# A change to a kernel

A Trainium2 kernel in raw Bass. Each change is traced through the code before it is run; then its result is given, and at the end why.

## The inputs

From the reference program:

~~~python
kernel_name = 'mk_xattn_ffn_d1_seqx_r4_fa3e8d'
~~~

The reference program's inputs, by name, type and shape:

~~~text
x: float32 [8, 256, 512]
fside_S2_0: float32 [256]
ctx_2048: float32 [8, 256, 512]
L0_xattn_k: float32 [32, 512]
L0_ffn_gate_w: float32 [8, 512]
L0_ffn_shared_wg: float32 [704, 512]
L0_ffn_shared_wu: float32 [704, 512]
L0_ffn_shared_wd: float32 [512, 704]
L0_ffn_exp_wg: float32 [8, 352, 512]
L0_ffn_exp_wu: float32 [8, 352, 512]
L0_ffn_exp_wd: float32 [8, 512, 352]
~~~

## The kernel

This version passes the check below. Parts that the changes do not touch are left out, as marked.

~~~python
from contextlib import ExitStack
import concourse.bass as bass
from concourse import mybir
ALU = mybir.AluOpType
ACT = mybir.ActivationFunctionType
AX_X = mybir.AxisListType.X
F32 = mybir.dt.float32
F16 = mybir.dt.float16
I32 = mybir.dt.int32
U32 = mybir.dt.uint32
P = 128
B, S, L = 8, 256, 512
NH = 8
H = S // NH
LB = L // P
HG = 8
G = H // HG
RG = HG * NH
TG = B * RG
Q = TG // P
T = B * S
COLS = B * NH * NH
E = 8
FF = 352
FK = -(-FF // P)
SFF = 704
SM = -(-SFF // P)
HALF = SFF % P
SH_GU = LB * 2 * SFF
SH_W = SH_GU + SM * L
SH_PIECE = 1024
SH_PIECES = -(-SH_W // SH_PIECE)
EX_W = 2 * LB * FF + FK * L
EX_PARTS = 4
EX_PIECE = EX_W // EX_PARTS
TILES = 2 * T // P + E - 1
EROWS = T + P
TROWS = E * EROWS + P
RING = 4
EPS = 1e-5
ROUTE_SCALE = 2.5
WS = 256.0
SLOTS = -(-TILES // RING) * RING
CONST_W = 4 * P + 20 + SLOTS + Q + 1
KREV = L + P
SPLITS = 3
DVE_LOWS = tuple(range(0, H, 2))
def xattn_moe(nc, x, ctx, ctx_hidden, skip, krev, gate_w, shared_w, expert_w, consts, table0, zeros, out):
    split_filters = nc.dram_tensor("split_filters", [H, 2 * KREV], F16).ap()
# ... lines 50 to 53 left out
    pair_rows = nc.dram_tensor("pair_rows", [TROWS, 2 * L], F16).ap()
    table = nc.dram_tensor("pair_table", [TROWS, 2], I32).ap()
    with ExitStack() as stack:
        def sb(name, shape, dt):
            return stack.enter_context(nc.sbuf_tensor(name, shape, dt))
        def sem(name):
            return stack.enter_context(nc.semaphore(name))
        ps = stack.enter_context(nc.psum_tensor("banks", [P, 8, 512], F32))
        arena = sb("arena", [P, E * EX_W], F32)
        place = [0]
        def carve(words):
            place[0] += words
            return arena[:, place[0] - words:place[0]]
# ... lines 67 to 99 left out
        def raw_piece(e, c):
            if isinstance(e, int) and 1 <= e <= 2:
                return arena[:, early[e] + c * EX_PIECE:early[e] + (c + 1) * EX_PIECE]
            return stage[c]
        kept = [b.bitcast(F16).rearrange("p (q t l) -> p q t l", q=Q, t=2)
                for b in (stages[:, 0:Q * L], stages[:, 0:Q * L], ctx_tok.rearrange("p q l -> p (q l)"),
                          normed.rearrange("p q l -> p (q l)"))]
        def feed(g, q):
            return normed[:, q, :] if g < G - 1 else skipped[q % 2][:]
        con = sb("con", [P, CONST_W], F32)
        ident, block8, before, ones = (con[:, i * P:(i + 1) * P] for i in range(4))
# ... lines 111 to 113 left out
        tile_no = con[0:1, 4 * P + 20:4 * P + 20 + SLOTS]
# ... lines 115 to 149 left out
        t_start = mixT[0:1, EX_PIECE + 2 * SLOTS * E:EX_PIECE + 2 * SLOTS * E + SLOTS]
        t_exp = sb("t_exp", [1, SLOTS], F32)
        t_row = sb("t_row", [1, SLOTS], F32)
        tile_row = sb("tile_row", [1, SLOTS], I32)
        tile_w = sb("tile_w", [1, SLOTS], I32)
        tile_need = sb("tile_need", [1, SLOTS], I32)
        ids = [sb(f"ids{i}", [P, 2], I32) for i in range(RING)]
        xg = [normed[:, i, :].bitcast(F16).rearrange("p (a t) -> p a t", t=P) for i in range(RING)]
        yg = [x_tok[0][:, i, :] for i in range(RING)]
        hgh = xfh[:, 2, 0:FK * P]
# ... lines 160 to 177 left out
        pairs_stored = sem("pairs_stored")
        ids_in = [sem(f"ids_in{i}") for i in range(RING)]
        rows_in = [sem(f"rows_in{i}") for i in range(RING)]
        added = sem("added")
        kv_ready = sem("kv_ready")
        kvh_ready = sem("kvh_ready")
        kvl_by_dve = sem("kvl_by_dve")
# ... lines 185 to 200 left out
        xf_ready = sem("xf_ready")
        xf_high = sem("xf_high")
        xf_low = sem("xf_low")
# ... lines 204 to 222 left out
        tiles_ready = sem("tiles_ready")
        dve_step = sem("dve_step")
        pool_passed = sem("pool_passed")
# ... lines 226 to 235 left out
        GATE, UP = bank[4], bank[5]
# ... lines 237 to 256 left out
        def turn_bank(name, g, k):
            n = sum(len(list(turns_of(*w))) for w in turn_order[:turn_order.index((name, g))])
            return bank[6 + (n + k) % 2]
        def toeplitz(s, part, d):
            return filt[s % 2][:, part * L + d * P:part * L + (d + 1) * P]
        def low_done(s):
            on_dve = sum(1 for i in DVE_LOWS if i <= s)
            return (kvl_by_dve, on_dve) if s in DVE_LOWS else (kvl_by_pool, s + 1 - on_dve)
        def heads(v):
            return v.rearrange("p (a r) -> p a r", r=RG)
        def shared_width(i):
            return min(SH_PIECE, SH_W - i * SH_PIECE) if isinstance(i, int) else SH_PIECE
        def shared_piece(i, down, gate_up):
            down_pieces = d_n // SH_PIECE
            if isinstance(i, int) and i < down_pieces:
                return down[:, i * SH_PIECE:(i + 1) * SH_PIECE]
            return gate_up[:, bass.ds((i - down_pieces) * SH_PIECE, shared_width(i))]
        def down_bank(g, q):
            return bank[4 + (q if isinstance(g, int) and g == G - 1 else q % 2)]
        def half_tile(m):
            return isinstance(m, int) and m == 0
# ... lines 278 to 285 left out
        def _(sp):
            def load_filter(s):
                if s > 0:
                    sp.wait_ge(filt_ready, s)
                sp.dma_start(filt_raw.rearrange("p (t l) -> p t l", t=2), filters[s]).then_inc(filt_in, 16)
            def load_rows(dst, src, done):
                for b2 in range(2):
                    sp.dma_start(dst[b2 * RG:(b2 + 1) * RG, :, :],
                                 src.rearrange("(q t) r l -> t r q l", t=2)[b2]).then_inc(done, 16)
            def load_context(g):
                sp.wait_ge(skip_done, Q * g)
                load_rows(ctx_tok, ctx_rows[g], ctx_in[g])
            def load_hidden(g):
                sp.dma_start(cT[g % 2], ctx_hidden[g]).then_inc(cT_in[g], 16)
            def store(dst, src, done):
                for b2 in range(2):
                    sp.dma_start(dst.rearrange("(q t) r l -> t r q l", t=2)[b2],
                                 src[b2 * RG:(b2 + 1) * RG, :, :]).then_inc(done, 16)
            def load_shared(i, par):
                sp.dma_start(stage[par][:, 0:SH_PIECE], shared_w[:, bass.ds(i * SH_PIECE, SH_PIECE)]
                             ).then_inc(stage_in[par], 16)
            def next_shared(i, par):
                sp.wait_ge(shared_l, i - 1)
                load_shared(i, par)
            def load_piece(e, c):
                done = early_in[e - 1][c] if isinstance(e, int) and 1 <= e <= 2 else stage_in[c]
                sp.dma_start(raw_piece(e, c), expert_w[bass.ds(e, 1), :, c * EX_PIECE:(c + 1) * EX_PIECE]
                             .rearrange("e p n -> (e p) n")).then_inc(done, 16)
            def load_expert(e, *parts):
                before = 0 if isinstance(e, int) and e == 3 else e - 1
                for c in parts or range(EX_PARTS):
                    sp.wait_ge(piece_l, before * EX_PARTS + c + 1)
                    load_piece(e, c)
            def turn_rows(g):
                if g > 0:
                    sp.wait_ge(gu_ready, SM * g)
                for q in range(Q):
                    sp.wait_ge(xf_low, Q * g + q + 1)
                    sp.dma_start(xf[:, :, :, q * P:(q + 1) * P].rearrange("p t a c -> p (t a) c"),
                                 kept[g][:, q].rearrange("p t l -> p (t l)"), transpose=True).then_inc(xf_in, 16)
# ... lines 326 to 390 left out
            load_expert(E - 3)
            def load_tile(t, slot):
                r = sp.value_load(tile_row[0:1, bass.ds(t, 1)], min_val=0, max_val=TROWS - P)
                sp.dma_start(xg[slot], pair_rows[bass.ds(r, P), :], transpose=True).then_inc(rows_in[slot], 16)
                sp.dma_start(ids[slot][:], table[bass.ds(r, P), :]).then_inc(ids_in[slot], 16)
            sp.wait_ge(tiles_ready, 1)
            sp.wait_ge(pads_sent, 16 * E)
            sp.wait_ge(rows_sent, 16 * 2 * Q * G)
# ... lines 399 to 405 left out
            store(out_rows[G - 1], x_tok[(G - 1) % 3], base_stored)
            with sp.Fori(0, TILES // RING - 1) as j:
                for u in range(RING):
                    sp.wait_ge(added, 16 * (j * RING + u + 1))
                    load_tile(RING + j * RING + u, u)
            for t in range(TILES // RING * RING, TILES):
                sp.wait_ge(added, 16 * (t - RING + 1))
                load_tile(t, t % RING)
            sp.wait_ge(base_stored, 32 * G)
            sp.wait_ge(init_done, 48)
            sp.wait_ge(added, 16 * TILES)
        @block.gpsimd
        def _(pool):
            def outer(s):
                g, h = divmod(s, HG)
                v = heads(vT[g % 2])[:, :, h * NH:(h + 1) * NH]
                c = heads(cT[g % 2])[:, :, h * NH:(h + 1) * NH]
                shape = [P, LB * B, NH, NH]
                if s >= 2:
                    pool.wait_ge(*low_done(s - 2))
                nc.gpsimd.tensor_tensor(kv[s % 2].rearrange("p (a j i) -> p a j i", i=NH, j=NH),
                                        v[:, :, None, :].to_broadcast(shape), c[:, :, :, None].to_broadcast(shape),
                                        ALU.mult).then_inc(kv_ready, 1)
            def low_parts(s):
                if s not in DVE_LOWS:
                    pool.wait_ge(kvh_ready, s + 1)
                    nc.gpsimd.tensor_tensor(kvl[s % SPLITS], kv[s % 2], kvh[s % SPLITS], ALU.subtract
                                            ).then_inc(kvl_by_pool, 1)
            def filter_low():
                pool.wait_ge(filt_split_h, 2)
                nc.gpsimd.tensor_tensor(filt_split[:, KREV:2 * KREV], filt_all, filt_split[:, 0:KREV], ALU.subtract
                                        ).then_inc(filt_split_l, 1)
            def inverse_root(n):
                pool.wait_ge(var_ready, n + 1)
                nc.gpsimd.tensor_tensor(rstd[:], var_eps[:], minus_half, ALU.pow).then_inc(rstd_ready, 1)
            def place(q, k):
                return bass.IndirectOffsetOnAxis(ap=row[:, q, k:k + 1], axis=0)
            def send_rows(g):
                pool.wait_ge(pair_ready, g + 1)
                pool.wait_ge(xf_low, Q * (g + 1))
                for q in range(Q):
                    for k in range(2):
                        nc.gpsimd.indirect_dma_start(out=pair_rows, out_offset=place(q, k), in_=kept[g][:, q].rearrange("p t l -> p (t l)"),
                                                     in_offset=None).then_inc(rows_sent, 16)
            def send_pads():
                for e in range(E):
                    behind = bass.IndirectOffsetOnAxis(ap=pad_row[:, e:e + 1], axis=0)
                    nc.gpsimd.indirect_dma_start(out=pair_rows, out_offset=behind, in_=kept[G - 1][:, 0].rearrange("p t l -> p (t l)"),
                                                 in_offset=None).then_inc(pads_sent, 16)
            def send_pairs():
                for q in range(Q):
                    for k in range(2):
                        nc.gpsimd.indirect_dma_start(out=table, out_offset=place(q, k), in_=pair[:, q, k, :],
                                                     in_offset=None).then_inc(pairs_stored, 16)
            def piece(i, par):
                width = shared_width(i)
                pool.wait_ge(piece_h, i + 1)
                nc.gpsimd.tensor_tensor(shared_piece(i, d_l, gu_l), stage[par][:, 0:width], shared_piece(i, d_h, gu_h),
                                        ALU.subtract).then_inc(shared_l, 1)
            filter_low()
            pool.wait_ge(const_in, 16)
            inverse_root(0)
            pool.wait_ge(tokT_done, Q)
            pool.wait_ge(cT_in[0], 16)
            outer(0)
            outer(1)
            inverse_root(1)
            for g in range(G):
                s0 = g * HG
                for h in range(HG):
                    low_parts(s0 + h)
                    if h == HG - 2 and g < G - 1:
                        pool.wait_ge(tokT_done, Q * (g + 2))
                        pool.wait_ge(cT_in[g + 1], 16)
                    if s0 + h + 2 < H:
                        outer(s0 + h + 2)
                    if g == 0:
                        piece(h, h % 2)
                    elif h == 0 and g >= 2:
                        send_pairs()
                    elif h == 1:
                        inverse_root(2 * g)
                    elif h == HG - 3 and g < G - 1:
                        inverse_root(2 * g + 1)
                if g == 0:
                    piece(8, 0)
                    pool.wait_ge(init_done, 48)
                else:
                    send_rows(g - 1)
            send_pairs()
            inverse_root(2 * G - 1)
            send_rows(G - 1)
            send_pads()
            send_pairs()
            def add_tile(t, slot):
                pool.wait_ge(r_y, t + 1)
                if not isinstance(t, int) or t > 0:
                    pool.wait_ge(added, 16 * t)
                pool.sem_inc(pool_passed, 1)
                pool.wait_ge(base_stored, 32 * G)
                nc.gpsimd.indirect_dma_start(
                    out=out, out_offset=bass.IndirectOffsetOnAxis(ap=ids[slot][:, 0:1], axis=0),
                    in_=yg[slot], in_offset=None, compute_op=ALU.add).then_inc(added, 16)
            add_tile(0, 0)
            with pool.Fori(0, (TILES - 3) // RING) as j:
                for u in range(1, RING + 1):
                    add_tile(RING * j + u, u % RING)
            for t in range(TILES - 2, TILES):
                add_tile(t, t % RING)
        @block.tensor
        def _(pe):
            turn = [0]
            def take():
                k = turn[0]
                turn[0] += 1
                if k >= 2:
                    pe.wait_ge(*turn_read[k - 2])
                return bank[6 + k % 2]
            def split_products(dst, w, x, n, first=0, end=None):
                for k in range(first, end or n):
                    (wh, wl), (xh, xl) = w(k), x(k)
                    nc.tensor.matmul(dst, wh, xh, start=(k == 0), stop=False)
                    nc.tensor.matmul(dst, wh, xl, start=False, stop=False)
                    last = nc.tensor.matmul(dst, wl, xh, start=False, stop=(k == n - 1))
                return last
            def convolve(s, blocks=range(LB)):
                if blocks[0] == 0:
                    pe.wait_ge(*low_done(s))
                    pe.wait_ge(filt_ready, s + 1)
                high, low = kvh[s % SPLITS], kvl[s % SPLITS]
                for n in blocks:
                    if s > 0:
                        pe.wait_ge(prod_done, LB * s - LB + 1 + n)
                    last = split_products(
                        bank[n], lambda m: (toeplitz(s, 0, n - m), toeplitz(s, 1, n - m)),
                        lambda m: (high[:, m * COLS:(m + 1) * COLS], low[:, m * COLS:(m + 1) * COLS]), n + 1)
                    last.then_inc(conv_ready, 1)
            def transpose_tile(dst, src, done):
                for lb in range(LB):
                    last = nc.tensor.transpose(dst[:, lb * P:(lb + 1) * P], src(lb), ident)
                last.then_inc(done, 1)
            def prepare(g):
                for q in range(Q):
                    t = take()
                    pe.wait_ge(v_ready, Q * g + q + 1)
                    transpose_tile(t, lambda lb: normed[:, q, lb * P:(lb + 1) * P], tokT_ready)
            def skip_sum(g, q):
                t = take()
                pe.wait_ge(skip_ready, Q * g + q + 1)
                nc.tensor.matmul(t, block8, skipped[q % 2][:], start=True, stop=True).then_inc(skipsum_ready, 1)
            def mix_out(g, tiles=range(Q)):
                pe.wait_ge(mix_done, HG * (g + 1))
                for q in tiles:
                    transpose_tile(take(), lambda lb: mixT[:, lb * TG + q * P:lb * TG + (q + 1) * P], outT_ready)
            def logits(g):
                t = take()
                pe.wait_ge(xf_in, 16 * Q * (g + 1))
                pe.wait_ge(gate_split_l, 1)
                for q in range(Q):
                    last = split_products(
                        t[:, q * E:(q + 1) * E],
                        lambda lb: (xfh[:, lb, q * P:(q + 1) * P], xfl[:, lb, q * P:(q + 1) * P]),
                        lambda lb: (gate_h[:, lb * E:(lb + 1) * E], gate_l[:, lb * E:(lb + 1) * E]), LB)
                last.then_inc(logit_ready, 1)
            def ranks(g):
                t = take()
                pe.wait_ge(picked_ready, g + 1)
                nc.tensor.matmul(t[:, 0:(Q + 1) * E], before16, picked[:].rearrange("p q e -> p (q e)"), start=True, stop=False)
                for k in range(Q):
                    last = nc.tensor.matmul(t[:, (k + 1) * E:(Q + 1) * E].rearrange("p (q e) -> p q e", e=E), ones16,
                                            picked[:, k:k + 1, :].to_broadcast([P, Q - k, E]), start=False,
                                            stop=(k == Q - 1))
                last.then_inc(rank_ready, 1)
            def gate_up(g, m, banks=(GATE, UP), ahead=0):
                pe.wait_ge(hm_done, SM * g + m + 1 - ahead)
                if g > 0:
                    pe.wait_ge(base_ready, Q * g)
                for half, dst in enumerate(banks[0:1] if half_tile(m) else banks):
                    def weights(lb):
                        c = bass.ds(lb * 2 * SFF + half * (SFF - HALF) + m * P, P)
                        return gu_h[:, c], gu_l[:, c]
                    last = split_products(dst, weights, lambda lb: (xfh[:, lb, :], xfl[:, lb, :]), LB)
                last.then_inc(gu_ready, 1)
# ... lines 589 to 622 left out
            for g in range(1, G):
# ... lines 624 to 630 left out
                if g == 1:
                    pe.wait_ge(shared_l, SH_PIECES)
                convolve(s0 + 2)
                convolve(s0 + 3, range(0, LB - 1))
                logits(g - 1)
                gate_up(g - 1, 0)
                convolve(s0 + 3, range(LB - 1, LB))
                gate_up(g - 1, 1)
                convolve(s0 + 4)
                ranks(g - 1)
                gate_up(g - 1, 2)
                if g < G - 1:
                    prepare(g + 1)
                for h in range(5, HG):
                    convolve(s0 + h)
                    if g < G - 1 and h >= HG - 2:
# ... lines 647 to 656 left out
            def weights_of(t):
                return pe.value_load(tile_w[0:1, bass.ds(t, 1)], min_val=0, max_val=(E - 1) * 2 * EX_W)
            def need_of(t):
                return pe.value_load(tile_need[0:1, t:t + 1], min_val=EX_PARTS, max_val=E * EX_PARTS)
# ... lines 661 to 673 left out
            def tile_gate_up(t, slot, n, w):
                pe.wait_ge(rows_in[slot], 16 * n)
                for half in range(2):
                    last = split_products(
                        bank[half][:, 0:FF],
                        lambda lb: (xg[slot][:, lb, :], xg[slot][:, LB + lb, :]),
                        lambda lb: (experts[:, bass.ds(w + (half * LB + lb) * FF, FF)],
                                    experts[:, bass.ds(w + EX_W + (half * LB + lb) * FF, FF)]), LB)
                    last.then_inc((r_gate, r_gu)[half], 1)
            def tile_hidden(t):
                pe.wait_ge(r_hm, t + 1)
                for k in range(FK):
                    c = min(k * P, FF - P)
                    last = nc.tensor.transpose(bank[3][:, k * P:(k + 1) * P], hm[:, c:c + P], ident)
                last.then_inc(r_hT, 1)
# ... lines 689 to 727 left out
        def _(act):
            def turn_filter(s):
                act.wait_ge(filt_in, 16 * (s + 1))
                if s >= 2:
                    act.wait_ge(conv_ready, LB * (s - 1))
                back = bass.AP(filt_raw.tensor, filt_raw.offset + L - 1, [filt_raw.ap[0], [L, 2], [-1, L]])
                nc.scalar.activation(filt[s % 2].rearrange("p (t l) -> p t l", t=2), back, ACT.Copy
                                     ).then_inc(filt_ready, 1)
            def high_parts(s):
                act.wait_ge(kv_ready, s + 1)
                if s >= SPLITS:
                    act.wait_ge(conv_ready, LB * (s - SPLITS + 1))
                nc.scalar.activation(kvh[s % SPLITS], kv[s % 2], ACT.Copy).then_inc(kvh_ready, 1)
            def next_parts(s):
                if s < H:
                    turn_filter(s)
                if s + 1 < H:
                    high_parts(s + 1)
            def layer_norm(src, done):
                for q in range(Q):
                    nc.scalar.activation(normed[:, q, :], src[:, q, :], ACT.Identity, bias=shift[:, q:q + 1],
                                         scale=rstd[:, q:q + 1]).then_inc(done, 1)
            def values(g):
                act.wait_ge(v_shift_ready, g + 1)
                if g == 1:
                    act.wait_ge(skip_ready, Q)
                if g >= 2:
                    act.wait_ge(xf_low, Q * (g - 1))
                layer_norm(x_tok[g % 3], v_ready)
            def turned(g):
                if g >= 2:
                    act.wait_ge(mix_done, HG * (g - 1))
                for q in range(Q):
                    act.wait_ge(tokT_ready, Q * g + q + 1)
                    nc.scalar.copy(vT[g % 2].rearrange("p (a t) -> p a t", a=LB)[:, :, q * P:(q + 1) * P],
                                   turn_bank("prep", g, q).rearrange("p (a t) -> p a t", a=LB)
                                   ).then_inc(tokT_done, 1)
            def feed_norm(g):
# ... lines 766 to 772 left out
                for q in range(Q):
                    if g == G - 1 and q >= 2:
                        act.wait_ge(xf_low, Q * g + q - 1)
                    x, by = x_tok[g % 3][:, q, :], dict(bias=shift[:, q:q + 1], scale=rstd[:, q:q + 1])
                    nc.scalar.activation(feed(g, q), x, ACT.Identity, **by).then_inc(xf_ready, 1)
                    nc.scalar.activation(kept[g][:, q, 0, :], x, ACT.Identity, **by).then_inc(xf_high, 1)
            def scores(g):
                act.wait_ge(logit_ready, g + 1)
                nc.scalar.activation(score[:], turn_bank("xf", g, 0)[:, 0:Q * E].rearrange("p (q e) -> p q e", e=E),
                                     ACT.Sigmoid, scale=1 / WS).then_inc(score_ready, 1)
            def gated(g, m, gate=GATE):
                act.wait_ge(gu_ready, SM * g + m + 1)
                p = slice(0, HALF if half_tile(m) else P)
                nc.scalar.activation(silu[p, :], gate[p, :], ACT.Silu, scale=1 / WS).then_inc(silu_ready, 1)
                act.wait_ge(hm_done, SM * g + m + 2)
                if g > 0:
                    act.wait_ge(down_ready, Q * g)
                nc.scalar.copy(hTh[p, bass.ds(m, 1), :].rearrange("p o t -> p (o t)"), hm[p, :]).then_inc(hh_ready, 1)
            def expert(e, *parts):
                for c in parts or range(EX_PARTS):
                    high = experts[:, e * (2 * EX_W) + c * EX_PIECE:e * (2 * EX_W) + (c + 1) * EX_PIECE]
                    if 2 <= e <= 3 and c == 0:
                        act.wait_ge(piece_l, EX_PARTS * e)
                    if e == 4 and c == 0:
                        act.wait_ge(rows_sent, 16 * 2 * Q * (G - 1))
                    if 1 <= e <= 2:
                        act.wait_ge(early_in[e - 1][c], 16)
                    else:
                        shared = len(range(c, SH_PIECES, 2)) if c < 2 else 0
                        act.wait_ge(stage_in[c], 16 * (shared + max(e - 1, 1)))
                    nc.scalar.activation(high, raw_piece(e, c), ACT.Copy, scale=WS).then_inc(piece_h, 1)
            def shared(i, par, n):
                act.wait_ge(stage_in[par], 16 * n)
                raw = stage[par][:, 0:shared_width(i)]
                nc.scalar.activation(shared_piece(i, d_h, gu_h), raw, ACT.Copy, scale=WS)
                nc.scalar.activation(raw, raw, ACT.Copy, scale=WS).then_inc(piece_h, 1)
# ... lines 809 to 813 left out
            turn_filter(0)
            high_parts(0)
            high_parts(1)
            act.wait_ge(small_in, 32)
            nc.scalar.activation(gate_h[:], gate_raw[:], ACT.Copy, scale=WS).then_inc(gate_split_h, 1)
            for g in range(G):
                s0 = g * HG
                for h in range(1, HG + 1):
                    if g == G - 1 and h == HG:
                        break
                    next_parts(s0 + h)
                    if g == 0:
                        shared(h - 1, (h - 1) % 2, (h - 1) // 2 + 1)
                        if h == 2:
                            values(1)
                        elif h == 5:
                            turned(1)
# ... lines 831 to 835 left out
                    elif h == 3:
                        scores(g - 1)
                        gated(g - 1, 0)
                    else:
                        gated(g - 1, h - 3)
                    if g < G - 1 and h == 4:
                        values(g + 1)
                    elif g < G - 1 and h == 5:
                        turned(g + 1)
                if g == 0:
                    shared(8, 0, 5)
            act.wait_ge(mix_done, H)
            expert(0, 0)
            gated(G - 2, SM - 1)
# ... lines 850 to 863 left out
            def tile_silu(t):
                act.wait_ge(r_gate, t + 1)
                nc.scalar.activation(silu[:, 0:FF], bank[0][:, 0:FF], ACT.Silu, scale=1 / WS).then_inc(r_silu, 1)
            def tile_out(t, slot, n):
                act.wait_ge(ids_in[slot], 16 * n)
                act.wait_ge(r_down, t + 1)
                if not isinstance(t, int) or t >= RING:
                    act.wait_ge(added, 16 * (t - RING + 1))
                nc.scalar.activation(yg[slot], bank[4], ACT.Copy, scale=ids[slot][:, 1:2].bitcast(F32)
                                     ).then_inc(r_y, 1)
            def tile_hidden_high(t):
                act.wait_ge(r_hT, t + 1)
                nc.scalar.copy(hgh, bank[3][:, 0:FK * P]).then_inc(r_hh, 1)
# ... lines 877 to 899 left out
        def _(dve):
            steps = [0]
            def link(*ins):
                for i in ins:
                    i.then_inc(dve_step, 1)
                    steps[0] += 1
                dve.wait_ge(dve_step, steps[0])
            def low_parts(s):
                if s in DVE_LOWS:
                    dve.wait_ge(kvh_ready, s + 1)
                    nc.vector.tensor_tensor(kvl[s % SPLITS], kv[s % 2], kvh[s % SPLITS], ALU.subtract
                                            ).then_inc(kvl_by_dve, 1)
            def finish(s, h, g):
                products(s, h, g)
                total(s, h)
            def products(s, h, g):
                if s > 0:
                    dve.wait_ge(mix_done, s)
                for n in range(LB):
                    dve.wait_ge(conv_ready, LB * s + n + 1)
                    c = heads(cT[g % 2])[:, n * B:(n + 1) * B, h * NH:(h + 1) * NH]
                    nc.vector.tensor_tensor(
                        prod[:, n * COLS:(n + 1) * COLS].rearrange("p (b j i) -> p b j i", i=NH, j=NH),
                        bank[n].rearrange("p (b j i) -> p b j i", i=NH, j=NH),
                        c[:, :, None, :].to_broadcast([P, B, NH, NH]), ALU.mult).then_inc(prod_done, 1)
            def total(s, h):
                dve.wait_ge(prod_done, LB * s + LB)
                nc.vector.tensor_reduce(heads(mixT)[:, :, h * NH:(h + 1) * NH],
                                        prod.rearrange("p (a j i) -> p a j i", i=NH, j=NH), AX_X, ALU.add
                                        ).then_inc(mix_done, 1)
            def moments(src):
                link(*[nc.vector.bn_stats(stats[:, q, :], src[:, q, :]) for q in range(Q)])
                link(*[nc.vector.bn_aggr(meanvar[:, q, :], stats[:, q, :]) for q in range(Q)])
                nc.vector.tensor_scalar(var_eps[:], meanvar[:, :, 1], EPS, None, ALU.add).then_inc(var_ready, 1)
            def shift_by(done):
                nc.vector.scalar_tensor_tensor(out=shift[:], in0=meanvar[:, :, 0], scalar=-1.0, in1=rstd[:],
                                               op0=ALU.mult, op1=ALU.mult).then_inc(done, 1)
            def value_moments(g):
                dve.wait_ge(x_in[g], 32)
                moments(x_tok[g % 3])
            def values(g):
                dve.wait_ge(rstd_ready, (0 if g == 0 else 2 * g - 1) + 1)
                shift_by(v_shift_ready)
            def skip_product(g, q):
# ... lines 944 to 949 left out
                nc.vector.scalar_tensor_tensor(out=skipped[q % 2][:], in0=ctx_tok[:, q, :], scalar=skip_col[:, g:g + 1],
                                               in1=normed[:, q, :], op0=ALU.mult, op1=ALU.mult).then_inc(skip_ready, 1)
            def skip_term(g, q):
                dve.wait_ge(skipsum_ready, Q * g + q + 1)
                c, r = ctx_tok[:, q, :], x_tok[g % 3][:, q, :]
                t = nc.vector.tensor_tensor(c, turn_bank("skip", g, q), c, ALU.mult)
                link(t)
                nc.vector.tensor_tensor(r, r, c, ALU.add).then_inc(skip_done, 1)
            def feed_low(g, tiles=range(Q)):
                for q in tiles:
                    dve.wait_ge(xf_ready, Q * g + q + 1)
                    dve.wait_ge(xf_high, Q * g + q + 1)
                    nc.vector.tensor_tensor(kept[g][:, q, 1, :], feed(g, q), kept[g][:, q, 0, :], ALU.subtract
                                            ).then_inc(xf_low, 1)
            def pick(g):
                dve.wait_ge(score_ready, g + 1)
                link(*[nc.vector.max(top[:, q, :], score[:, q, :]) for q in range(Q)])
                link(*[nc.vector.max_index(topi[:, q, :], top[:, q, :], score[:, q, :]) for q in range(Q)])
                link(nc.vector.tensor_copy(topf[:], topi[:, :, 0:2]))
                shape = [P, Q, 2, E]
                for k in range(2):
                    shape = [P, Q, E]
                    i = nc.vector.tensor_tensor(onehot[:, :, k, :], iota8[:, None, :].to_broadcast(shape),
                                                topf[:, :, k:k + 1].to_broadcast(shape), ALU.is_equal)
                    link(i)
                nc.vector.tensor_tensor(picked[:, 0:Q, :], onehot[:, :, 0, :], onehot[:, :, 1, :], ALU.add
                                        ).then_inc(picked_ready, 1)
            def pairs(g):
                t = turn_bank("rank", g, 0)
                if g > 0:
                    dve.wait_ge(pairs_stored, 16 * 2 * Q * g)
                    dve.wait_ge(rows_sent, 16 * 2 * Q * g)
                dve.wait_ge(rank_ready, g + 1)
                link(nc.vector.tensor_tensor(rank[:], t[:, 0:Q * E].rearrange("p (q e) -> p q e", e=E),
                                             next_row[:, None, :].to_broadcast([P, Q, E]), ALU.add))
                nc.vector.tensor_tensor(next_row[:], next_row[:], t[:, Q * E:(Q + 1) * E], ALU.add
                                        ).then_inc(rank_used, 1)
                for k in range(2):
                    i = nc.vector.tensor_tensor(rankhot[:, :, k, :], onehot[:, :, k, :], rank[:], ALU.mult)
                    link(i)
                link(nc.vector.tensor_reduce(rowf[:], rankhot[:], AX_X, ALU.add))
                link(nc.vector.tensor_copy(row[:], rowf[:]),
                     nc.vector.tensor_scalar(pad_row[:], next_row[:], part_no, None, ALU.add),
                     nc.vector.tensor_scalar(tok_ids[:], row_base, float(RG * g), None, ALU.add),
                     nc.vector.tensor_tensor(wsum[:], top[:, :, 0], top[:, :, 1], ALU.add))
                link(nc.vector.tensor_scalar(wsum[:], wsum[:], 1e-20, None, ALU.add))
                link(nc.vector.reciprocal(winv[:], wsum[:]))
                link(nc.vector.tensor_tensor(wtop[:], top[:, :, 0:2], winv[:, :, None].to_broadcast([P, Q, 2]), ALU.mult))
                link(nc.vector.tensor_scalar(pair[:, :, :, 1].bitcast(F32), wtop[:], ROUTE_SCALE / WS, None, ALU.mult),
                     nc.vector.tensor_copy(pair[:, :, 0, 0], tok_ids[:]))
                nc.vector.tensor_copy(pair[:, :, 1, 0], tok_ids[:]).then_inc(pair_ready, 1)
            def tile_table():
# ... lines 1002 to 1014 left out
                                                    op0=ALU.mult, op1=ALU.add))
                link(nc.vector.tensor_tensor(t_row[:], t_row[:], t_start, ALU.subtract),
                     nc.vector.tensor_scalar(tile_w[:], t_exp[:], float(E - 1), float(2 * EX_W), ALU.min, ALU.mult))
                link(nc.vector.tensor_scalar(t_exp[:], t_exp[:], float(E - 1), None, ALU.min))
                link(nc.vector.tensor_scalar(tile_need[:], t_exp[:], float(EX_PARTS), float(EX_PARTS), ALU.mult, ALU.add))
                nc.vector.tensor_scalar(tile_row[:], t_row[:], float(E * EROWS // P), float(P), ALU.min, ALU.mult
                                        ).then_inc(tiles_ready, 1)
            def gated(g, m, up=UP):
                dve.wait_ge(silu_ready, SM * g + m + 1)
                if not isinstance(m, int) or SM * g + m > 0:
                    dve.wait_ge(hl_ready, SM * g + m)
                p = slice(0, HALF if half_tile(m) else P)
                if half_tile(m):
                    up = GATE[HALF:2 * HALF, :]
                nc.vector.scalar_tensor_tensor(out=hm[p, :], in0=up, scalar=1 / WS, in1=silu[p, :], op0=ALU.mult,
                                               op1=ALU.mult).then_inc(hm_done, 1)
                dve.wait_ge(hh_ready, SM * g + m + 1)
                one = "p o t -> p (o t)"
                nc.vector.tensor_tensor(hTl[p, bass.ds(m, 1), :].rearrange(one), hm[p, :],
                                        hTh[p, bass.ds(m, 1), :].rearrange(one), ALU.subtract).then_inc(hl_ready, 1)
            def add_shared(g, q):
                dve.wait_ge(down_ready, Q * g + q + 1)
                r = x_tok[g % 3][:, q, :]
                nc.vector.scalar_tensor_tensor(out=r, in0=down_bank(g, q), scalar=1 / WS, in1=r, op0=ALU.mult,
                                               op1=ALU.add).then_inc(base_ready, 1)
            def mixed(g):
                for q in range(Q):
# ... lines 1042 to 1049 left out
            def mixed_shift(g):
                dve.wait_ge(rstd_ready, (2 * g + 2 if g < G - 1 else 2 * G - 1) + 1)
                shift_by(shift_ready)
            def expert_piece(e, c):
                at = e * (2 * EX_W) + c * EX_PIECE
                dve.wait_ge(piece_h, SH_PIECES + e * EX_PARTS + c + 1)
                nc.vector.scalar_tensor_tensor(
                    out=experts[:, bass.ds(at + EX_W, EX_PIECE)], in0=raw_piece(e, c), scalar=WS,
                    in1=experts[:, bass.ds(at, EX_PIECE)], op0=ALU.mult, op1=ALU.subtract).then_inc(piece_l, 1)
            def expert(e, *parts):
                for c in parts or range(EX_PARTS):
                    expert_piece(e, c)
# ... lines 1062 to 1095 left out
            for g in range(1, G):
# ... lines 1097 to 1103 left out
                    for q in range(Q):
                        add_shared(g - 2, q)
                low_parts(s0 + 2)
                if g > 1:
                    feed_low(g - 1)
                products(s0 + 1, 1, g)
                if g == 1:
                    feed_low(g - 1)
                total(s0 + 1, 1)
                low_parts(s0 + 3)
                finish(s0 + 2, 2, g)
                low_parts(s0 + 4)
                pick(g - 1)
                gated(g - 1, 0)
                for h in range(3, HG):
                    if h > 3:
                        low_parts(s0 + h + 1)
                    finish(s0 + h, h, g)
                    if h == 4:
                        pairs(g - 1)
                    if g == G - 1 and h == HG - 1:
                        expert(0, 0)
                    if g < G - 1 and h >= HG - 2:
                        skip_term(g + 1, 2 * h - 2 * HG + 4)
# ... lines 1128 to 1138 left out
            add_shared(G - 2, 1)
            add_shared(G - 2, 2)
            expert(0, 2)
            feed_low(G - 1)
            add_shared(G - 2, 3)
            expert(0, 3)
            expert(1, 0)
# ... lines 1146 to 1160 left out
            def tile_gated(t):
                dve.wait_ge(r_gu, t + 1)
                dve.wait_ge(r_silu, t + 1)
                nc.vector.scalar_tensor_tensor(out=hm[:, 0:FF], in0=bank[1][:, 0:FF], scalar=1 / WS,
                                               in1=silu[:, 0:FF], op0=ALU.mult, op1=ALU.mult).then_inc(r_hm, 1)
            def tile_hidden_low(t):
                dve.wait_ge(r_hh, t + 1)
                nc.vector.tensor_tensor(hgl, bank[3][:, 0:FK * P], hgh, ALU.subtract).then_inc(r_hl, 1)
            tile_gated(0)
            tile_hidden_low(0)
# ... lines 1171 to 1202 left out
def kernel(x, fside_S2_0, ctx_2048, L0_xattn_k, L0_ffn_gate_w, L0_ffn_shared_wg, L0_ffn_shared_wu, L0_ffn_shared_wd,
# ... lines 1204 to 1207 left out
    def rows(w, n):
        w = w.reshape(*w.shape[:-2], n, P, w.shape[-1])
        w = np.moveaxis(w, -3, -2)
        return w.reshape(*w.shape[:-2], n * w.shape[-1])
    def padded(w, n):
        return np.concatenate([w, np.zeros((*w.shape[:-1], n - w.shape[-1]), w.dtype)], -1)
# ... lines 1214 to 1217 left out
    gate, up, whole = a["sg"].T, a["su"].T, SFF - HALF
# ... lines 1219 to 1221 left out
    whole = (FK - 1) * P
# ... lines 1223 to 1225 left out
    arrays = {
        "x": a["x"], "ctx": a["ctx"],
        "ctx_hidden": a["ctx"].reshape(B, G, RG, LB, P).transpose(1, 4, 3, 0, 2).reshape(G, P, LB * TG),
        "skip": np.tile(a["skip"].reshape(G, RG).T, (2, 1)),
# ... lines 1230 to 1237 left out
    args = [nc.dram_tensor(k, v.shape, mybir.dt.from_np(v.dtype), kind="ExternalInput").ap() for k, v in arrays.items()]
    out = nc.dram_tensor("out", (T + P, L), F32, kind="ExternalOutput").ap()
# ... lines 1240 to 1243 left out
~~~

## The check

Each version is built for the chip and then run in the instruction-level simulator with its race detector on. The run must end, and the outputs must be finite and agree with the reference within bounds. A version can fail by a data race, a semaphore race, a deadlock, NaN or inf, wrong values, a read of memory that it has not written, or a refusal by the build. The simulator fills memory that was never written with NaN and refuses most reads of bytes that still belong to an earlier tile. The race detector takes semaphore waits and drains, with what follows from them, as order. Queue order serves between TensorE's matmuls and transposes, except in the row-tile case below; on another engine it does not order a compute instruction's write after an earlier compute instruction's read, whatever the distance. It also counts as data races, when nothing orders them, two engines on one PSUM bank and 32-partition quadrant, reads included; two matmuls from different row tiles of one tiling mode into one bank and quadrant; and two Pool instructions in which different Q7 cores both read or both write the same 16 partitions, the cores being counted from each operand's start partition. A wait on an engine's compute instruction covers its earlier compute instructions. Most reads of SBUF or PSUM bytes last written under another tensor's name are refused, padding included.

## Change 1, to the kernel above

~~~diff
--- before.py
+++ after.py
@@ -153,6 +153,7 @@
         tile_row = sb("tile_row", [1, SLOTS], I32)
         tile_w = sb("tile_w", [1, SLOTS], I32)
         tile_need = sb("tile_need", [1, SLOTS], I32)
+        tile_prev = sb("tile_prev", [1, SLOTS], I32)
         ids = [sb(f"ids{i}", [P, 2], I32) for i in range(RING)]
         xg = [normed[:, i, :].bitcast(F16).rearrange("p (a t) -> p a t", t=P) for i in range(RING)]
         yg = [x_tok[0][:, i, :] for i in range(RING)]
@@ -178,7 +179,7 @@
         pairs_stored = sem("pairs_stored")
         ids_in = [sem(f"ids_in{i}") for i in range(RING)]
         rows_in = [sem(f"rows_in{i}") for i in range(RING)]
-        added = sem("added")
+        added = [sem(f"added{i}") for i in range(2)]
         kv_ready = sem("kv_ready")
         kvh_ready = sem("kvh_ready")
         kvl_by_dve = sem("kvl_by_dve")
@@ -406,14 +407,15 @@
             store(out_rows[G - 1], x_tok[(G - 1) % 3], base_stored)
             with sp.Fori(0, TILES // RING - 1) as j:
                 for u in range(RING):
-                    sp.wait_ge(added, 16 * (j * RING + u + 1))
+                    sp.wait_ge(added[u % 2], 16 * (j * (RING // 2) + u // 2 + 1))
                     load_tile(RING + j * RING + u, u)
             for t in range(TILES // RING * RING, TILES):
-                sp.wait_ge(added, 16 * (t - RING + 1))
+                sp.wait_ge(added[t % 2], 16 * ((t - RING) // 2 + 1))
                 load_tile(t, t % RING)
             sp.wait_ge(base_stored, 32 * G)
             sp.wait_ge(init_done, 48)
-            sp.wait_ge(added, 16 * TILES)
+            for i in range(2):
+                sp.wait_ge(added[i], 16 * len(range(i, TILES, 2)))
         @block.gpsimd
         def _(pool):
             def outer(s):
@@ -438,6 +440,12 @@
             def inverse_root(n):
                 pool.wait_ge(var_ready, n + 1)
                 nc.gpsimd.tensor_tensor(rstd[:], var_eps[:], minus_half, ALU.pow).then_inc(rstd_ready, 1)
+            def feed_low(g):
+                for q in range(Q):
+                    pool.wait_ge(xf_ready, Q * g + q + 1)
+                    pool.wait_ge(xf_high, Q * g + q + 1)
+                    nc.gpsimd.tensor_tensor(kept[g][:, q, 1, :], feed(g, q), kept[g][:, q, 0, :], ALU.subtract
+                                            ).then_inc(xf_low, 1)
             def place(q, k):
                 return bass.IndirectOffsetOnAxis(ap=row[:, q, k:k + 1], axis=0)
             def send_rows(g):
@@ -480,38 +488,52 @@
                     if s0 + h + 2 < H:
                         outer(s0 + h + 2)
                     if g == 0:
-                        piece(h, h % 2)
+                        if h > 0:
+                            piece(h - 1, (h - 1) % 2)
                     elif h == 0 and g >= 2:
                         send_pairs()
                     elif h == 1:
                         inverse_root(2 * g)
+                        feed_low(g - 1)
                     elif h == HG - 3 and g < G - 1:
                         inverse_root(2 * g + 1)
                 if g == 0:
+                    piece(7, 1)
                     piece(8, 0)
                     pool.wait_ge(init_done, 48)
                 else:
                     send_rows(g - 1)
             send_pairs()
             inverse_root(2 * G - 1)
+            feed_low(G - 1)
             send_rows(G - 1)
             send_pads()
             send_pairs()
-            def add_tile(t, slot):
+            def add_tile(t, slot, own, other):
                 pool.wait_ge(r_y, t + 1)
-                if not isinstance(t, int) or t > 0:
-                    pool.wait_ge(added, 16 * t)
+                if other is not None:
+                    pool.wait_ge(added[1 - slot % 2], other)
+                pool.sem_inc(pool_passed, 1)
+                if own is not None:
+                    pool.wait_ge(added[slot % 2], own)
                 pool.sem_inc(pool_passed, 1)
                 pool.wait_ge(base_stored, 32 * G)
                 nc.gpsimd.indirect_dma_start(
                     out=out, out_offset=bass.IndirectOffsetOnAxis(ap=ids[slot][:, 0:1], axis=0),
-                    in_=yg[slot], in_offset=None, compute_op=ALU.add).then_inc(added, 16)
-            add_tile(0, 0)
-            with pool.Fori(0, (TILES - 3) // RING) as j:
+                    in_=yg[slot], in_offset=None, compute_op=ALU.add).then_inc(added[slot % 2], 16)
+            def before_of(t):
+                return pool.value_load(tile_prev[0:1, bass.ds(t, 1)], min_val=16, max_val=16 * TILES)
+            add_tile(0, 0, None, None)
+            add_tile(1, 1, None, 16)
+            add_tile(2, 2, 16, 16)
+            pool.wait_ge(tiles_ready, 1)
+            for t in range(3, RING + 1):
+                add_tile(t, t % RING, 16 * (t // 2), before_of(t))
+            with pool.Fori(1, (TILES - 3) // RING) as j:
                 for u in range(1, RING + 1):
-                    add_tile(RING * j + u, u % RING)
+                    add_tile(RING * j + u, u % RING, 16 * ((RING // 2) * j + u // 2), before_of(RING * j + u))
             for t in range(TILES - 2, TILES):
-                add_tile(t, t % RING)
+                add_tile(t, t % RING, 16 * (t // 2), before_of(t))
         @block.tensor
         def _(pe):
             turn = [0]
@@ -544,8 +566,8 @@
                 for lb in range(LB):
                     last = nc.tensor.transpose(dst[:, lb * P:(lb + 1) * P], src(lb), ident)
                 last.then_inc(done, 1)
-            def prepare(g):
-                for q in range(Q):
+            def prepare(g, tiles=range(Q)):
+                for q in tiles:
                     t = take()
                     pe.wait_ge(v_ready, Q * g + q + 1)
                     transpose_tile(t, lambda lb: normed[:, q, lb * P:(lb + 1) * P], tokT_ready)
@@ -631,16 +653,19 @@
                 if g == 1:
                     pe.wait_ge(shared_l, SH_PIECES)
                 convolve(s0 + 2)
-                convolve(s0 + 3, range(0, LB - 1))
+                if g == 1:
+                    convolve(s0 + 3, range(0, LB - 1))
                 logits(g - 1)
                 gate_up(g - 1, 0)
-                convolve(s0 + 3, range(LB - 1, LB))
+                convolve(s0 + 3, range(LB - 1, LB) if g == 1 else range(LB))
+                ranks(g - 1)
                 gate_up(g - 1, 1)
                 convolve(s0 + 4)
-                ranks(g - 1)
+                if g < G - 1:
+                    prepare(g + 1, range(0, 2))
                 gate_up(g - 1, 2)
                 if g < G - 1:
-                    prepare(g + 1)
+                    prepare(g + 1, range(2, Q))
                 for h in range(5, HG):
                     convolve(s0 + h)
                     if g < G - 1 and h >= HG - 2:
@@ -754,10 +779,10 @@
                 if g >= 2:
                     act.wait_ge(xf_low, Q * (g - 1))
                 layer_norm(x_tok[g % 3], v_ready)
-            def turned(g):
+            def turned(g, tiles=range(Q)):
                 if g >= 2:
                     act.wait_ge(mix_done, HG * (g - 1))
-                for q in range(Q):
+                for q in tiles:
                     act.wait_ge(tokT_ready, Q * g + q + 1)
                     nc.scalar.copy(vT[g % 2].rearrange("p (a t) -> p a t", a=LB)[:, :, q * P:(q + 1) * P],
                                    turn_bank("prep", g, q).rearrange("p (a t) -> p a t", a=LB)
@@ -814,6 +839,7 @@
             turn_filter(0)
             high_parts(0)
             high_parts(1)
+            next_parts(1)
             act.wait_ge(small_in, 32)
             nc.scalar.activation(gate_h[:], gate_raw[:], ACT.Copy, scale=WS).then_inc(gate_split_h, 1)
             for g in range(G):
@@ -821,9 +847,12 @@
                 for h in range(1, HG + 1):
                     if g == G - 1 and h == HG:
                         break
-                    next_parts(s0 + h)
                     if g == 0:
                         shared(h - 1, (h - 1) % 2, (h - 1) // 2 + 1)
+                        if h == HG:
+                            shared(8, 0, 5)
+                    next_parts(s0 + h + 1)
+                    if g == 0:
                         if h == 2:
                             values(1)
                         elif h == 5:
@@ -836,14 +865,14 @@
                     elif h == 3:
                         scores(g - 1)
                         gated(g - 1, 0)
+                    elif g < G - 1 and h == 5:
+                        turned(g + 1, range(0, 2))
+                        gated(g - 1, h - 3)
+                        turned(g + 1, range(2, Q))
                     else:
                         gated(g - 1, h - 3)
                     if g < G - 1 and h == 4:
                         values(g + 1)
-                    elif g < G - 1 and h == 5:
-                        turned(g + 1)
-                if g == 0:
-                    shared(8, 0, 5)
             act.wait_ge(mix_done, H)
             expert(0, 0)
             gated(G - 2, SM - 1)
@@ -867,8 +896,8 @@
             def tile_out(t, slot, n):
                 act.wait_ge(ids_in[slot], 16 * n)
                 act.wait_ge(r_down, t + 1)
-                if not isinstance(t, int) or t >= RING:
-                    act.wait_ge(added, 16 * (t - RING + 1))
+                if n > 1 if isinstance(n, int) else True:
+                    act.wait_ge(added[slot % 2], 16 * ((RING // 2) * (n - 2) + slot // 2 + 1))
                 nc.scalar.activation(yg[slot], bank[4], ACT.Copy, scale=ids[slot][:, 1:2].bitcast(F32)
                                      ).then_inc(r_y, 1)
             def tile_hidden_high(t):
@@ -912,10 +941,10 @@
             def finish(s, h, g):
                 products(s, h, g)
                 total(s, h)
-            def products(s, h, g):
+            def products(s, h, g, blocks=range(LB)):
                 if s > 0:
                     dve.wait_ge(mix_done, s)
-                for n in range(LB):
+                for n in blocks:
                     dve.wait_ge(conv_ready, LB * s + n + 1)
                     c = heads(cT[g % 2])[:, n * B:(n + 1) * B, h * NH:(h + 1) * NH]
                     nc.vector.tensor_tensor(
@@ -955,12 +984,6 @@
                 t = nc.vector.tensor_tensor(c, turn_bank("skip", g, q), c, ALU.mult)
                 link(t)
                 nc.vector.tensor_tensor(r, r, c, ALU.add).then_inc(skip_done, 1)
-            def feed_low(g, tiles=range(Q)):
-                for q in tiles:
-                    dve.wait_ge(xf_ready, Q * g + q + 1)
-                    dve.wait_ge(xf_high, Q * g + q + 1)
-                    nc.vector.tensor_tensor(kept[g][:, q, 1, :], feed(g, q), kept[g][:, q, 0, :], ALU.subtract
-                                            ).then_inc(xf_low, 1)
             def pick(g):
                 dve.wait_ge(score_ready, g + 1)
                 link(*[nc.vector.max(top[:, q, :], score[:, q, :]) for q in range(Q)])
@@ -1016,7 +1039,13 @@
                 link(nc.vector.tensor_tensor(t_row[:], t_row[:], t_start, ALU.subtract),
                      nc.vector.tensor_scalar(tile_w[:], t_exp[:], float(E - 1), float(2 * EX_W), ALU.min, ALU.mult))
                 link(nc.vector.tensor_scalar(t_exp[:], t_exp[:], float(E - 1), None, ALU.min))
-                link(nc.vector.tensor_scalar(tile_need[:], t_exp[:], float(EX_PARTS), float(EX_PARTS), ALU.mult, ALU.add))
+                link(nc.vector.tensor_scalar(tile_need[:], t_exp[:], float(EX_PARTS), float(EX_PARTS), ALU.mult, ALU.add),
+                     nc.vector.tensor_tensor(t_start[:, 1:SLOTS], t_exp[:, 1:SLOTS], t_exp[:, 0:SLOTS - 1], ALU.is_equal),
+                     nc.vector.tensor_scalar(tile_prev[:], tile_no, 1.0, None, ALU.add))
+                link(nc.vector.tensor_scalar(tile_prev[:], tile_prev[:], 1, None, ALU.arith_shift_right))
+                link(nc.vector.tensor_copy(t_exp[:], tile_prev[:]))
+                link(nc.vector.tensor_tensor(t_exp[:, 1:SLOTS], t_exp[:, 1:SLOTS], t_start[:, 1:SLOTS], ALU.subtract))
+                link(nc.vector.tensor_scalar(tile_prev[:], t_exp[:], 16.0, None, ALU.mult))
                 nc.vector.tensor_scalar(tile_row[:], t_row[:], float(E * EROWS // P), float(P), ALU.min, ALU.mult
                                         ).then_inc(tiles_ready, 1)
             def gated(g, m, up=UP):
@@ -1104,23 +1133,24 @@
                     for q in range(Q):
                         add_shared(g - 2, q)
                 low_parts(s0 + 2)
-                if g > 1:
-                    feed_low(g - 1)
-                products(s0 + 1, 1, g)
-                if g == 1:
-                    feed_low(g - 1)
-                total(s0 + 1, 1)
+                finish(s0 + 1, 1, g)
                 low_parts(s0 + 3)
                 finish(s0 + 2, 2, g)
                 low_parts(s0 + 4)
+                if g == 1:
+                    products(s0 + 3, 3, g, range(0, LB - 1))
                 pick(g - 1)
                 gated(g - 1, 0)
                 for h in range(3, HG):
                     if h > 3:
                         low_parts(s0 + h + 1)
-                    finish(s0 + h, h, g)
                     if h == 4:
                         pairs(g - 1)
+                    if g == 1 and h == 3:
+                        products(s0 + 3, 3, g, range(LB - 1, LB))
+                        total(s0 + 3, 3)
+                    else:
+                        finish(s0 + h, h, g)
                     if g == G - 1 and h == HG - 1:
                         expert(0, 0)
                     if g < G - 1 and h >= HG - 2:
@@ -1139,7 +1169,6 @@
             add_shared(G - 2, 1)
             add_shared(G - 2, 2)
             expert(0, 2)
-            feed_low(G - 1)
             add_shared(G - 2, 3)
             expert(0, 3)
             expert(1, 0)
~~~

### Trace

1. Hunks in order.
- `tile_prev` [1, SLOTS] I32 is added. `added` becomes two semaphores, split by tile parity.
- SP reload waits and its final waits use `added[par]`.
- `feed_low` moves from DVE to Pool (`kept`, `feed`, `xf_low`); Pool pieces run one `h` later.
- `add_tile` waits `added` by parity; the other parity's value comes from `tile_prev`.
- PE: `ranks` is earlier, `prepare` is split 2+2, and `convolve(s0 + 3)` is split only for g = 1.
- ACT: `next_parts` runs one step further ahead, `shared(8)` moves, `turned` is split.
- `tile_out` waits on `added[slot % 2]`.
- DVE: `products` takes blocks, `pairs` is earlier, `feed_low` is gone, and `tile_table` computes `tile_prev`.

2. Constants. H = 32, G = 4, Q = 4, SM = 6, TILES = 4096/128 + 7 = 39, SLOTS = 40. SBUF grows by 160 bytes.

3. Does the parity arithmetic match the tiles? SP waits `16 * (j * (RING // 2) + u // 2 + 1)`.
- j=0, u=3: `added[1]` ≥ 32, tiles 1 and 3, before loading tile 7.
- j=7, u=3: `added[1]` ≥ 256, up to tile 31, before tile 35.
- t=38: `added[0]` ≥ 288, up to tile 34.
- The last waits are 320 and 304. `tile_out` at slot 1, n=2 waits for 16, tile 1.
- Pool's loop has j = 1..8, so t = 5..36; then 37 and 38. `own` at t=8 is 64, tiles 0, 2, 4, 6.

All counts agree, and one DMA per parity is in flight, so no threshold is met by mixed increments.

4. Is g = 0 on ACT, Pool and SP still live? The extra `next_parts(1)` needs `kv_ready` 3, from `outer(2)` at Pool h=0, ahead of any piece. At h=3 ACT does `shared(2)`, then `high_parts(5)` waits for `outer(5)`; Pool issues it before `piece(2)`. `shared(8)` needs `shared_l` 7, from `piece(6)` at Pool h=7. ACT then runs `high_parts(10)`, whose `outer(10)` follows pieces 7 and 8, both already fed. No cycle there.

5. Can `feed_low(g - 1)` on Pool block `outer(s0 + 4)`? It follows `inverse_root(2 * g)` at h=1, and `outer(s0 + 3)` is already issued. ACT at h=1 needs only `kv_ready` s0+4. At h=2 `high_parts(s0 + 4)` needs the later `outer(s0 + 4)`, so `feed_norm(g - 1)` must precede that call. Its call site is left out; the printed lines show no cycle.

6. Do the g ≥ 1 moves deadlock? At g=2, PE runs `convolve(18)`, logits, gate_up 0, `convolve(19)`, ranks. `convolve(19)` waits on products of 18, which precede `pick`. `pick` waits on `scores` at ACT h=3, behind `high_parts(21)`; its `outer(21)` needs `low_done(19)`, Pool's own. `prepare(3, range(0, 2))` needs `values(3)` at ACT h=4, already ahead of ACT's `gated(1, 2)`. `prepare` tiles 2 and 3 need the bank readers of tiles 0 and 1, which `turned` now issues before `gated`. The take order logits, ranks, prepare is unchanged, so `turn_bank` still agrees.

7. For g = 1, blocks 0..2 of `products(s0 + 3)` precede `pick`; PE issues those convolutions before logits. Block 3 and one `total` follow, with `prod_done` still rising four per s.

8. Which waits leave DVE with `feed_low`? Its `xf_ready`/`xf_high` waits protected `shift` against ACT's reads. `pick` waits on `score_ready`, a later ACT instruction. Pool waits on `xf_ready` and `xf_high` before rewriting `rstd`; the `xf_high` wait covers ACT's last read of it. Pool's subtraction uses SBUF only, legal for that engine. For `kept[3]` over `normed`, the new write waits on the same `xf_high` as the old one.

9. Is `tile_prev` written and correct? The chain links `(tile_no + 1) >> 1`, minus the equality flag, times 16, before `tiles_ready`; Pool waits for that. Assuming `tile_no` counts from 0 (constants left out), t=3 gives 32, or 16 when tiles 3 and 2 share an expert; t=38 gives 304 or 288. The minimum of 16 holds. The reads of `t_start` and `t_exp` end before their rewrites through `link`.

10. What does the smaller value leave unordered? With equal flags, tile t waits through t-2 on its own parity and through t-3 on the other; the accumulates of t-1 and t are both in flight. For full tiles of one expert the tokens differ, so output rows differ.

11. Does that hold for tiles past the last expert? The flag is computed after `ALU.min` with `E - 1`, so every such tile carries expert 7, equal to its neighbour. 39 is the ceiling of the sum of rounded-up counts; ordinary routing of 4096 pairs over 8 experts gives about 36, leaving about three surplus tiles. `tile_row` clamps at `E * EROWS // P` = 136, times 128 = 17408. If the partly printed `tile_table` sends surplus tiles past 136, as the clamp suggests, each loads the same 128 `ids`. `out` has only P spare rows anyway.

12. Following tiles 37 and 38 as surplus: `other` for 38 is 16 × (19 − 1) = 288, that is odd tiles to 35. `own` is 304, even tiles to 36. Tile 37's accumulate into the same `out` rows is not waited for, and neither `r_y` nor `base_stored` depends on it. The Trainium skill's DMA page says nothing holds the bytes between an accumulate's read and its write, even on one ring, and that the earlier semaphore must be waited for. The old `added >= 16 * t` did so. Expert 7's last partly filled tile beside the first surplus tile has the same overlap if its pad ids are spare rows.

13. Weighing. Counts, banks and cross-engine order close on the printed lines, apart from the unseen `feed_norm` call site. The surplus accumulates share DRAM rows with no order between them on every schedule. The added values probably land in padding rows, so a data race is the likely report rather than wrong values. Residual doubt lies in the left-out ids and row formula, and in whether surplus tiles occur for this input.

Verdict before the run: it fails with a data race (chance of passing: 36 in 100).

### Result

The version failed with a data race.

~~~text
RaceCondition: Single-core race (core 0)
READ(out) without proper synchronization with prior op WRITE(out) that updates added1 to 288, but this READ only waited on added1 >= 272. Both are SDMA packets (numbered per (queue, engine) ring, over the whole run, in the order their producers registered them): prior is packet #107 on SWDGE queue 0 (qPoolDynamic) engine 14; current is packet #108 on SWDGE queue 0 (qPoolDynamic) engine 14: same ring (engine 14), but no packet from #107 up to (not including) #108 carries DMB, and a bit on the later packet itself orders nothing before it. Remedy: DMB on the earlier packet (or one between them) i [cut]
Prior Instruction I-1100 :  PL DMACopy out=[dt.float32@out_set:[[512, 2176], [1, 512]]] in=[dt.float32@x_tok0_set+1536:[[2048, 128], [1, 512]], dt.int32@ids3_set:[[2, 128], [1, 1]], R[Pool_last_index_1098]] queue=qPoolDynamic mode=Copy oob_is_err=True cce_op=AluOpType.add single_packet=False ant_dge_precooked=False  update:S[added1]+=16
Current Instruction I-1128 :  PL DMACopy out=[dt.float32@out_set:[[512, 2176], [1, 512]]] in=[dt.float32@x_tok0_set:[[2048, 128], [1, 512]], dt.int32@ids0_set:[[2, 128], [1, 1]], R[Pool_last_index_1126]] queue=qPoolDynamic mode=Copy oob_is_err=True cce_op=AluOpType.add single_packet=False ant_dge_precooked=False  update:S[added0]+=16
~~~

## Trying a fix

Steps 11 and 12 found it. Prior is tile 35 (`added1` to 288, `ids3`); current is tile 36 (`ids0`), which waited only for 272, tile 33. Message cut. Equality must be false for surplus tiles, so `t_exp` is compared before its own clamp.

~~~diff
--- before.py
+++ after.py
@@ -1039,7 +1039,8 @@
                 link(nc.vector.tensor_tensor(t_row[:], t_row[:], t_start, ALU.subtract),
                      nc.vector.tensor_scalar(tile_w[:], t_exp[:], float(E - 1), float(2 * EX_W), ALU.min, ALU.mult))
+                link(nc.vector.scalar_tensor_tensor(out=t_start[:, 1:SLOTS], in0=t_exp[:, 0:SLOTS - 1], scalar=float(E - 1),
+                                                    in1=t_exp[:, 1:SLOTS], op0=ALU.min, op1=ALU.is_equal))
                 link(nc.vector.tensor_scalar(t_exp[:], t_exp[:], float(E - 1), None, ALU.min))
                 link(nc.vector.tensor_scalar(tile_need[:], t_exp[:], float(EX_PARTS), float(EX_PARTS), ALU.mult, ALU.add),
-                     nc.vector.tensor_tensor(t_start[:, 1:SLOTS], t_exp[:, 1:SLOTS], t_exp[:, 0:SLOTS - 1], ALU.is_equal),
                      nc.vector.tensor_scalar(tile_prev[:], tile_no, 1.0, None, ALU.add))
                 link(nc.vector.tensor_scalar(tile_prev[:], tile_prev[:], 1, None, ALU.arith_shift_right))
~~~

The predecessor is clamped to 7 and the current tile is not. If surplus tiles carry 8, as the later clamps make likely, both the first and every later surplus tile compare unequal and wait for all earlier accumulates; tile 36 then waits for 288. Full tiles of one expert still overlap. `link` orders the flag after the last read of `t_start` and before the clamp. The main risks are the left-out formula for `t_exp` and a hidden later fault. Chance of passing: 86 in 100.

The patched version passed the check.

The pass confirms that tile 36 no longer leaves tile 35 in flight for this input; the patched version was not run on a chip. The try guessed at the left-out `t_exp` formula, and the pass bears out that surplus tiles compare unequal. The patch cures the fault. It gives up only the overlap of a surplus tile with the tile before it; flagged neighbours with true tokens keep theirs. No other printed place needs mending.

## Why change 1 failed

The rule comes from the Trainium skill's page "DMA: Bandwidth & Descriptors": an accumulate into bytes that an earlier one may still write needs that one's completion semaphore, even on the same ring. The base kernel waited for `added` ≥ 16·t before every add after the first. The lost addition is real on trn2. Whether a meaningful output row suffers is unclear, because ids and padding are set in left-out lines.

The trace in hindsight. The verdict was right. Steps 10 to 12 decided it, and they hold: the flag is taken after `ALU.min`, and a set flag leaves tile t−1 unwaited. Step 12 worked 37 and 38 in numbers, while the message names 35 and 36; its closing sentence, on "Expert 7's last partly filled tile beside the first surplus tile", likely describes the reported pair. Steps 11 and 12 rested on left-out `tile_table` and id lines and on a guess of about 36 used tiles; step 5 rested on the unseen `feed_norm` call. For this input in the simulator, the patched version's pass settles the doubts on deadlock and `feed_low`, since those lines stay the same.

To carry over. When an accumulate's wait is relaxed for neighbours of one group, check whether the group number was clamped before the comparison, and follow the surplus tiles and padding rows that the clamp folds into the last group.
